# Graph layer: edge messages summed per node, two-layer MLP, residual, layer norm

A Trainium2 kernel in raw Bass, and a series of changes to it. Each change is traced through the code, then its result is given.

Edges are cut into chunks of 640. For the leading counted chunks, the `x` rows enter through count matrices that PE multiplies with `x_parts`. For the others, Pool gathers `x` rows into `xmsg` and `mix` adds them to the edge rows in `gmsg`. Every chunk then becomes a `product`: DVE writes a one-hot in `mark`, PE multiplies into `chunk_ps`, and DVE's `add` puts the window into `agg`. Pool, DVE and PE walk one slot schedule from `plan` and `timeline`, and semaphores such as `mixed`, `marked`, `summed` and `added` order them. At the end `signs` decides through `redo_i` whether a general path recomputes the sums, and the MLP and normalisation follow.

## The inputs

The reference program's inputs, by name, type and shape:

~~~text
x: float32 [12500, 64]
src: int32 [400000]
dst: int32 [400000]
edge_attr_64: float32 [400000, 64]
L0_gnn_W1: float32 [64, 128]
L0_gnn_b1: float32 [128]
L0_gnn_W2: float32 [128, 64]
L0_gnn_b2: float32 [64]
~~~

## The kernel

This version passes the check below. Parts that the changes do not touch are left out, as marked.

~~~python
import math
import numpy as np
from collections import namedtuple
from contextlib import ExitStack
import concourse.bass as bass
from concourse import mybir
P = 128
LN_EPS = 1e-5
PARTS = 3
TOP = 256
CROWS = 88
FINE = 16
RARE = 1e-7
Unit = namedtuple("Unit", "first width nodes block row passes")
Slot = namedtuple("Slot", "group col n width key_cols pieces")
Piece = namedtuple("Piece", "unit at cols opens closes")
def rare_above(mean, cap):
    if mean >= cap:
        return False
    term, total, k = math.exp(-mean + (cap + 1) * math.log(mean) - math.lgamma(cap + 2)), 0.0, cap + 1
    while term > 1e-30:
        total, k = total + term, k + 1
        term *= mean / k
    return total <= RARE
def plan(n_nodes, n_edges, counted, hi):
    before = lambda n: n_edges * math.sqrt(min(n, n_nodes) / n_nodes)
    spread = lambda e: math.sqrt(e * (1 - e / n_edges))
# ... lines 28 to 30 left out
    def runs(n, w):
        d, t = before(n + w) - before(n), 1
        while not rare_above(d, P * t - (FINE - 1)):
            t += 1
        return t
# ... lines 36 to 71 left out
    for g in range(groups):
        low, high = windows[g * P][0], windows[min(at, g * P + P) - 1][0]
        a = math.floor((before(low) - 5.5 * spread(before(low))) / FINE) - 1
        b = math.ceil((before(high) + 5.5 * spread(before(high))) / FINE) + 1
        ranges.append((max(0, a), min(counted // FINE, b)))
    return units, slots, windows, ranges
def within(value, top):
    return value if isinstance(value, int) else value.with_bounds(min_val=0, max_val=top)
def timeline(units, slots, groups, gathered, counted):
    cost = [x.n * (195 + 92 * x.width) + 500 for x in slots]
    S, total = len(slots), sum(cost)
    FIRST, LAST = 90.0, 36.0 + 7.4 * gathered + 1.4 * groups
    begin, run = [], 0
    for c in cost:
        begin.append(FIRST + (LAST - FIRST) * run / total)
        run += c
    chunk = (LAST - 36.0) / gathered
    gathers_at = [[] for _ in range(S + 1)]
    s = 0
    for g in range(5 * gathered):
        while s < S and begin[s] < 36.0 + chunk * g / 5:
            s += 1
        gathers_at[s].append(divmod(g, 5))
    jobs = [(36.0 + chunk * (k + 1.4) + 6.0, "gather", k) for k in range(gathered)]
    jobs += [(70.0 + (LAST - 70.0) * (i + .5) / counted, "count", i) for i in range(counted)]
    jobs.sort()
    jobs_at = [[] for _ in range(S + 1)]
    s = 0
    for place, (_, kind, i) in enumerate(jobs):
        t = jobs[min(place | 1, len(jobs) - 1)][0]
        while s < S and begin[s] < t:
            s += 1
        jobs_at[s].append((place, kind, i))
    return gathers_at, jobs_at
def build(nc, x, src, dst, edge_attr, w1, b1, w2, b2, out):
    f32, i32, i16, bf16 = mybir.dt.float32, mybir.dt.int32, mybir.dt.int16, mybir.dt.bfloat16
    f16 = mybir.dt.float16
    ALU, ACT, AX = mybir.AluOpType, mybir.ActivationFunctionType, mybir.AxisListType
    N, D = x.shape
    E = src.shape[0]
    HID = w1.shape[1]
    TILES = 5
    CHUNK = P * TILES
    NCH = E // CHUNK
    ROWS = NCH // TILES
    ROW = TILES * CHUNK
    RT = TILES * TILES
    CCH = CROWS * TILES
    GCH = NCH - CCH
    COUNTED = CCH * CHUNK
    assert NCH * CHUNK == E and ROWS * TILES == NCH and ROWS <= P
    SHIFT = 6
    WIN = 1 << SHIFT
    NWIN = -(-N // WIN)
    width_of = lambda kind, i: WIN
    HI = -(-N // P)
    LOG_P = P.bit_length() - 1
    FH = 8
    FN = FH * P
    FB = N // FN
    FREST = HI - FB * FH
    LAST = N - (HI - 1) * P
    AGG = max(HI * P, N + WIN)
    assert FB % 2 == 0 and FREST == 2 and FREST * P <= 512
    FINES = ROW // FINE
    CFINE = CROWS * FINES
    UNITS, SLOTS, WINDOWS, RANGES = plan(N, E, COUNTED, HI)
    NU, NS, GROUPS = len(UNITS), len(SLOTS), len(RANGES)
    BLOCKS = UNITS[-1].block + 1
    assert UNITS[-1].first + UNITS[-1].nodes <= N and BLOCKS >= 4 and GROUPS <= P
    SPAN = max(b - a for a, b in RANGES)
    REC = 3 * FINE
    RUN = P // FINE
    PAD = max(0, max(RANGES[r // P][1] + RUN * j + RUN for r, (_, _, j) in enumerate(WINDOWS)) - CFINE)
    assert PAD <= 5 * P
    DENSE = [u for u, x in enumerate(UNITS) if max(x.passes) * P > TOP]
    LIST = GROUPS * P
    BLOCK_UNITS = [[u for u, x in enumerate(UNITS) if x.block == b] for b in range(BLOCKS)]
    BLOCK_ROWS = [sum(UNITS[u].nodes for u in us) for us in BLOCK_UNITS]
    BLOCK_NODE = [UNITS[us[0]].first for us in BLOCK_UNITS]
    UNIT_END = {p.unit: s for s, x in enumerate(SLOTS) for p in x.pieces if p.closes}
    BLOCK_END = [UNIT_END[us[-1]] for us in BLOCK_UNITS]
    PIECES = [(s, k) for s, x in enumerate(SLOTS) for k in range(len(x.pieces))]
    SLOT_PIECES = [sum(len(x.pieces) for x in SLOTS[:s + 1]) for s in range(NS)]
    UNIT_PIECES = {SLOTS[s].pieces[k].unit: n + 1 for n, (s, k) in enumerate(PIECES)}
    BANKS = 3
    GROUP_FIRST = [next(s for s, x in enumerate(SLOTS) if x.group == g) for g in range(GROUPS)]
    GROUP_LAST = [max(s for s, x in enumerate(SLOTS) if x.group == g) for g in range(GROUPS)]
    GATHERS_AT, JOBS_AT = timeline(UNITS, SLOTS, GROUPS, GCH, CCH)
    PLACE = {(kind, i): place for jobs in JOBS_AT for place, kind, i in jobs}
    at_slots = lambda pairs: {s: [g for t, g in pairs if t == s] for s in {t for t, _ in pairs}}
    EARLY_GROUPS = 2
    later = range(EARLY_GROUPS, GROUPS)
    SEARCH_LOAD = at_slots([(max(0, GROUP_FIRST[g] - 18), g) for g in later])
    SEARCH = at_slots([(max(0, GROUP_FIRST[g] - 11), g) for g in later])
    SUBTRACT = at_slots([(max(0, GROUP_FIRST[g] - 5), g) for g in later])
    TURN_TABLE = at_slots([(max(0, GROUP_FIRST[g] - 6), g) for g in later])
    MULTIPLY, TURN_SUMS, ADD_SUMS = {}, {}, {}
    for b in range(BLOCKS):
        s0, s1 = BLOCK_END[b] + 2, (BLOCK_END[b + 1] - 1 if b + 1 < BLOCKS else NS)
        s0, n = min(s0, NS), max(1, s1 - s0)
        for k in range(n):
            MULTIPLY.setdefault(min(s0 + k, NS), []).append((b, HI * k // n, HI * (k + 1) // n))
        to = min(s0 + n + 2, NS)
        while to < NS and any(t in TURN_TABLE for t in range(to, to + 4)):
            to += 1
        TURN_SUMS.setdefault(to, []).append(b)
        ADD_SUMS.setdefault(min(to + 3, NS), []).append(b)
    XC = PARTS * D + 1
    LAG = 2
    AT_REGS = 16
    OSLOTS = 4
    RING = 3
    TABLES = 3
    GSLOTS, XSLOTS, CSLOTS = 10, 3, 6
    edge_v = edge_attr.rearrange("(c p j) f -> c p (j f)", p=P, j=TILES)
    src_v = src.rearrange("(t e) -> t e", t=ROWS)
    dst_v = dst.rearrange("(t e) -> t e", t=ROWS)
    x_v = x[0:(HI - 1) * P, :].rearrange("(h p) f -> p h f", p=P)
    src_c = src.rearrange("(c p j) -> c p j", p=P, j=TILES)
    out_v = out[0:(HI - 1) * P, :].rearrange("(h p) f -> p h f", p=P)
    record_dram = nc.dram_tensor("edge_records", (CFINE + PAD, REC), i16, kind="Internal").ap()
    most_dram = nc.dram_tensor("fine_most", (CFINE,), i16, kind="Internal").ap()
    chunk_dram = nc.dram_tensor("chunk_rows", (2, NCH), i32, kind="Internal").ap()
    with ExitStack() as ctx:
        def sb(name, shape, dt=f32):
            return ctx.enter_context(nc.sbuf_tensor(name, shape, dt))
        def sem(name):
            return ctx.enter_context(nc.semaphore(name))
# ... lines 201 to 206 left out
        zeros_b = sb("zeros_b", [D, 1], bf16)
        lists = sb("lists", [P, AGG])
        agg = lists[0:D, :]
        counts = [sb(f"counts{k}", [P, HI * P], bf16) for k in range(2)]
        x_parts = sb("x_parts", [P, HI * XC], bf16)
        degrees = sb("degrees", [P, BLOCKS])
        over = sb("over", [P, len(DENSE)])
        rel_t = sb("rel_t", [P, NCH * TILES], i16)
        idx_t = sb("idx_t", [P, GCH * TILES], i32)
        idx_redo = sb("idx_redo", [P, TILES], i32)
        cmsg = sb("cmsg", [P, CSLOTS * TILES * D])
        gmsg = sb("gmsg", [P, GSLOTS * TILES * D])
        xmsg = sb("xmsg", [P, XSLOTS * TILES * D])
# ... lines 220 to 262 left out
        XH = HI // 2
# ... lines 264 to 275 left out
        counted_ps = ctx.enter_context(nc.psum_tensor("counted_ps", [P, 2048], f32))
# ... lines 277 to 281 left out
        chunk_ps = [ctx.enter_context(nc.psum_tensor(f"chunk_ps{k}", [P, 512], f32)) for k in range(2)]
        sums_ps = ctx.enter_context(nc.psum_tensor("sums_ps", [P, 512], f32))
        turn_ps = ctx.enter_context(nc.psum_tensor("turn_ps", [P, 512], f32))
        consts_made, lists_made, idents_made = sem("consts_made"), sem("lists_made"), sem("idents_made")
        dst_in, src_in, weights_in, x_in = sem("dst_in"), sem("src_in"), sem("weights_in"), sem("x_in")
        lists_moved, list_read, list_turned, list_kept = (sem("lists_moved"), sem("list_read"), sem("list_turned"),
                                                          sem("list_kept"))
        step, most_made, rel_made, records_made, chunk_made = (sem("step"), sem("most_made"), sem("rel_made"),
                                                               sem("records_made"), sem("chunk_made"))
        src_copied = sem("src_copied")
        turned = {n: sem(f"turned_{n}") for n in ("idx", "rel")}
        taken = {n: sem(f"taken_{n}") for n in ("idx", "rel")}
        most_out, records_out, chunk_out_done, chunk_rows_in = (sem("most_out"), sem("records_out"), sem("chunk_out_done"),
                                                                sem("chunk_rows_in"))
        x_pad, x_ones = sem("x_pad"), sem("x_ones")
        parted = [[sem(f"parted{h}_{k}") for k in range(PARTS)] for h in range(2)]
        rest = [sem("rest0"), sem("rest1")]
        b2_parted, b2_rest = sem("b2_parted"), sem("b2_rest")
        agg_zeroed, degrees_zeroed = sem("agg_zeroed"), sem("degrees_zeroed")
        most_in = [sem("most_in0"), sem("most_in1")]
        searched, run_ready = sem("searched"), sem("run_ready")
        records_in = [sem("records_in0"), sem("records_in1")]
        keys_ready, tables_turned, tables_copied = sem("keys_ready"), sem("tables_turned"), sem("tables_copied")
        slot_made, piece_used, iotas_set = sem("slot_made"), sem("piece_used"), sem("iotas_set")
        unit_kept, unit_checked = sem("unit_kept"), sem("unit_checked")
# ... lines 307 to 324 left out
        TURNED = {"idx": (in_chunk(src_f), [count_ps[0][:, 0:512], count_ps[0][:, 512:1024]], 4),
                  "rel": (in_chunk(rel), [count_ps[1][:, 0:512], count_ps[1][:, 512:1024]], 4)}
        def turns(name):
            _, banks, per = TURNED[name]
            for g, k in enumerate(range(0, RT, per)):
                n = min(per, RT - k)
                yield k, n, banks[g % 2][:, 0:n * ROWS].rearrange("p (k t) -> p k t", k=n)
        NTURNS = {name: len(list(turns(name))) for name in TURNED}
        ADDED = {}
# ... lines 334 to 342 left out
        ALL_ADDED = len(ADDED)
        assert ALL_ADDED == NCH + BLOCKS
        LISTS = 0
# ... lines 346 to 355 left out
        NLISTS = 2 * len(runs_of) + 2
        CONSTS = 9
# ... lines 358 to 361 left out
            def load_gathered(k):
                s = k % GSLOTS
                sp.dma_start(gmsg[:, s * TILES * D:(s + 1) * TILES * D], edge_v[CCH + k]).then_inc(gin[s], 16)
            def load_counted(i):
                s = i % CSLOTS
                sp.dma_start(cmsg[:, s * TILES * D:(s + 1) * TILES * D], edge_v[i]).then_inc(cin[s], 16)
            def load_most(g):
                a, b = RANGES[g]
                if g >= 2:
                    sp.wait_ge(searched, g - 1)
                sp.dma_start(most_b[g % 2][:, 0:b - a],
                             most_dram[a:b].rearrange("(o n) -> o n", o=1).broadcast_to([P, b - a])).then_inc(most_in[g % 2], 16)
# ... lines 374 to 426 left out
            def load_x(b, k):
                sp.dma_start(x_res[k], x_v[:, bass.ds(within(b * FH, (FB - 1) * FH), FH), :]).then_inc(x_res_in[k], 16)
# ... lines 429 to 431 left out
            def store(b, k):
                sp.wait_ge(out_ready, b + 1)
                sp.dma_start(out_v[:, bass.ds(within(b * FH, (FB - 1) * FH), FH), :], outb[k]).then_inc(stored[k], 16)
# ... lines 435 to 450 left out
        def _(pool):
# ... lines 452 to 454 left out
            nc.gpsimd.affine_select(out=ident[:, :], in_=ident[:, :], compare_op=ALU.not_equal, fill=1.0, base=0,
                                    pattern=[[-1, P]], channel_multiplier=1).then_inc(idents_made, 1)
            def iota(to, pattern, base, done):
                nc.gpsimd.iota(to, pattern=pattern, base=base, channel_multiplier=0,
                               allow_small_or_imprecise_dtypes=True).then_inc(done, 1)
# ... lines 460 to 469 left out
            iota(iota_lo[:, :], [[1, P]], 0, consts_made)
            nc.gpsimd.memset(ones_b[:, :], 1.0).then_inc(consts_made, 1)
            nc.gpsimd.memset(zeros_b[:, :], 0.0).then_inc(consts_made, 1)
            nc.gpsimd.memset(eps[:, :], LN_EPS).then_inc(consts_made, 1)
            nc.gpsimd.memset(less_top[:, :], -float(TOP)).then_inc(consts_made, 1)
            nc.gpsimd.memset(zero[:, :], 0.0).then_inc(consts_made, 1)
            nc.gpsimd.memset(ones_f[:, :], 1.0).then_inc(signs_made, 1)
            nc.gpsimd.memset(signs[:, :], 0.0).then_inc(signs_made, 1)
            nc.gpsimd.memset(degrees[:, :], 0.0).then_inc(degrees_zeroed, 1)
            pool.wait_ge(lists_moved, 32)
            nc.gpsimd.memset(x_all[:, (HI - 1) * D:], 0.0).then_inc(x_pad, 1)
            def gather(k, j):
                t = k % XSLOTS
                if k >= XSLOTS and j == 0:
                    pool.wait_ge(mixed, k - XSLOTS + 1)
                at, of = t * TILES + j, k * TILES + j
                pool.indirect_dma_start(xmsg[:, at * D:(at + 1) * D], None, x,
                                        bass.IndirectOffsetOnAxis(ap=idx_t[:, of:of + 1], axis=0)
                                        ).then_inc(gathered[t], 16)
            def mix(k):
                s, t = k % GSLOTS, k % XSLOTS
                pool.wait_ge(gin[s], 16 * (k // GSLOTS + 1))
                pool.wait_ge(gathered[t], 16 * TILES * (k // XSLOTS + 1))
                to = gmsg[:, s * TILES * D:(s + 1) * TILES * D]
                nc.gpsimd.tensor_tensor(to, to, xmsg[:, t * TILES * D:(t + 1) * TILES * D], ALU.add).then_inc(mixed, 1)
            def load_records(g):
                pool.wait_ge(run_ready, g + 1)
                pool.wait_ge(records_out, 32)
                if g >= 2:
                    pool.wait_ge(tables_turned, g - 1)
                pool.indirect_dma_start(records[g % 2][:, :], None, record_dram,
                                        bass.IndirectOffsetOnAxis(ap=run_at[g % 2][:, 0:1], axis=0)
                                        ).then_inc(records_in[g % 2], 16)
            pool.wait_ge(taken["idx"], NTURNS["idx"])
            for s in range(NS + 1):
                for g in SEARCH.get(s - 3, []):
                    load_records(g)
                for k, j in GATHERS_AT[s]:
                    gather(k, j)
                    if j == 1 and k:
                        mix(k - 1)
                    if (k, j) == (2, 4):
                        for g in range(EARLY_GROUPS):
                            load_records(g)
            mix(GCH - 1)
            pool.wait_ge(redo_known, 1)
            redo = pool.value_load(redo_i[0:1, 0:1], min_val=0, max_val=1)
            with pool.If(0 < redo):
                nc.gpsimd.iota(win_start, pattern=[[WIN, NWIN]], base=0, channel_multiplier=0,
                               allow_small_or_imprecise_dtypes=True).then_inc(redo_iota, 1)
                with pool.Fori(32, 32 * NCH + 1, 32) as due:
                    pool.wait_ge(consts_made, CONSTS)
                    pool.wait_ge(redo_in, due)
                    for j in range(TILES):
                        pool.indirect_dma_start(gmsg[:, j * D:(j + 1) * D], None, x,
                                                bass.IndirectOffsetOnAxis(ap=idx_redo[:, j:j + 1], axis=0),
                                                compute_op=ALU.add).then_inc(redo_gathered, 16)
            def normalize(b, k, n=FH, first=False):
                pool.wait_ge(rstd_ready, b + 1)
                if not first:
                    pool.wait_ge(stored[k], b * 8 - 8 * k)
                nc.gpsimd.tensor_tensor(outb[k][:, 0:n, :], cen[k][:, 0:n, :],
                                        rstd[k][:, 0:n].unsqueeze(2).broadcast_to([P, n, D]),
                                        ALU.mult).then_inc(out_ready, 1)
# ... lines 534 to 543 left out
            def part(h, k):
                if k == 0:
                    act.wait_ge(x_in, 32)
                else:
                    act.wait_ge(rest[h], k)
                nc.scalar.copy(x_part(h, k),
                               x_half[h].rearrange("p (h f) -> p h f", h=XH)).then_inc(parted[h][k], 1)
# ... lines 551 to 558 left out
            def copy_tables(g):
                act.wait_ge(tables_turned, g + 1)
                if g >= TABLES:
                    act.wait_ge(slot_made, GROUP_LAST[g - TABLES] + 1)
                nc.scalar.activation(tables[g % TABLES][:, :, :], turn_ps[:, 0:2 * P].unsqueeze(2).broadcast_to([P, 2 * P, 2]),
                                     ACT.Relu, bias=zero[:, 0:1]).then_inc(tables_copied, 1)
# ... lines 565 to 590 left out
            def copy_sums(b):
                n = BLOCK_ROWS[b]
                act.wait_ge(block_summed, b + 1)
                if b >= 1:
                    act.wait_ge(sums_turned, b)
                else:
                    act.wait_ge(degrees_zeroed, 1)
                nc.scalar.copy(degrees[0:n, b:b + 1], sums_ps[0:n, XC - 1:XC])
                nc.scalar.copy(sums[0:n, 0:XC - 1], sums_ps[0:n, 0:XC - 1]).then_inc(sums_copied, 1)
# ... lines 600 to 615 left out
            def relu(b, k, n=FH, first=False):
                act.wait_ge(hid_summed, b + 1)
                if not first:
                    act.wait_ge(y_summed, b - 1)
                nc.scalar.activation(hid[k][:, 0:n * P], count_ps[k][:, 0:n * P], ACT.Relu,
                                     bias=b1_sb[:, 0:1]).then_inc(hid_ready, 1)
            def square(b, k, n=FH):
                act.wait_ge(cen_ready, b + 1)
                nc.scalar.activation(sq[k][:, 0:n, :], cen[k][:, 0:n, :], ACT.Square).then_inc(sq_ready, 1)
            def root(b, k, n=FH):
                act.wait_ge(var_ready, b + 1)
                nc.scalar.activation(std[k][:, 0:n], var[k][:, 0:n], ACT.Sqrt, bias=eps[:, 0:1],
                                     scale=1.0 / D).then_inc(std_ready, 1)
# ... lines 629 to 643 left out
        def _(dve):
            chain = [0]
            def link(ins):
                chain[0] += 1
                ins.then_inc(step, 1)
                dve.wait_ge(step, chain[0])
# ... lines 650 to 652 left out
            nc.vector.scalar_tensor_tensor(out=record_out[:, :, FINE:FINE + FINE // 2].bitcast(f16),
                                           in0=fine(hi_i[0:CROWS, :]), scalar=-float(P), in1=fine(src_i[0:CROWS, :]),
                                           op0=ALU.mult, op1=ALU.add).then_inc(records_made, 1)
            dve.wait_ge(dst_in, 16)
            nc.vector.tensor_reduce(most[:, :], fine(dst_i), axis=AX.X, op=ALU.max).then_inc(most_made, 1)
            nc.vector.scalar_tensor_tensor(out=record_out[:, :, 0:FINE], in0=fine(dst_i[0:CROWS, :]), scalar=float(HI),
                                           in1=fine(hi_i[0:CROWS, :]), op0=ALU.mult, op1=ALU.add).then_inc(records_made, 1)
            link(nc.vector.tensor_reduce(least[:, :], dst_i.rearrange("t (s e) -> t s e", s=TILES), axis=AX.X, op=ALU.min))
            nc.vector.tensor_tensor(rel.rearrange("t (s e) -> t s e", s=TILES), dst_i.rearrange("t (s e) -> t s e", s=TILES),
# ... lines 662 to 666 left out
            dve.wait_ge(most_made, 1)
            link(nc.vector.tensor_reduce(chunk_most[:, :], most[:, :].rearrange("t (s k) -> t s k", s=TILES), axis=AX.X,
                                         op=ALU.max))
            link(nc.vector.tensor_tensor(span_i[:, :], chunk_most[:, :], least[:, :], ALU.subtract))
            nc.vector.tensor_scalar(chunk_out[:, 0, :], span_i[:, :], SHIFT, None, ALU.arith_shift_right).then_inc(chunk_made, 1)
            nc.vector.tensor_copy(chunk_out[:, 1, :], least[:, :]).then_inc(chunk_made, 1)
            dve.wait_ge(idents_made, 2)
            nc.vector.tensor_copy(ident_h[:, :], ident[:, :]).then_inc(idents_made, 1)
            dve.wait_ge(list_turned, 1)
            nc.vector.tensor_copy(node_t[:, :], turn_ps[:, 0:GROUPS]).then_inc(list_kept, 1)
            nc.vector.tensor_scalar(node_key[:, :], turn_ps[:, 0:GROUPS], float(HI), -1.0, ALU.mult,
                                    ALU.add).then_inc(list_kept, 1)
            nc.vector.tensor_copy(run_t[:, :], turn_ps[:, P:P + GROUPS]).then_inc(list_kept, 1)
            dve.wait_ge(list_kept, 3)
            def search(g):
                a, b = RANGES[g]
                dve.wait_ge(most_in[g % 2], 16 * (g // 2 + 1))
                nc.vector.tensor_scalar(less_b[:, 0:b - a], most_b[g % 2][:, 0:b - a], node_t[:, g:g + 1], 0.0, ALU.is_lt,
                                        ALU.add, accum_out=found[g % 2][:, 0:1]).then_inc(searched, 1)
                dve.wait_ge(searched, g + 1)
                if g >= 2:
                    dve.wait_ge(records_in[g % 2], 16 * (g // 2))
                nc.vector.scalar_tensor_tensor(out=run_at[g % 2][:, :], in0=found[g % 2][:, :], scalar=float(a),
                                               in1=run_t[:, g:g + 1], op0=ALU.add, op1=ALU.add).then_inc(run_ready, 1)
            def subtract(g):
                dve.wait_ge(records_in[g % 2], 16 * (g // 2 + 1))
                if g >= 2:
                    dve.wait_ge(tables_turned, g - 1)
                low = records[g % 2][:, :].bitcast(f16).rearrange("p (b k) -> p b k", k=REC)[:, :, 2 * FINE:REC]
                nc.vector.tensor_copy(lows[g % 2][:, :].rearrange("p (b e) -> p b e", e=FINE), low).then_inc(keys_ready, 1)
                of = records[g % 2][:, :].bitcast(f32).rearrange("p (b k) -> p b k", k=REC // 2)[:, :, 0:FINE]
                nc.vector.tensor_scalar(keys[g % 2][:, :].rearrange("p (b e) -> p b e", e=FINE), of, node_key[:, g:g + 1],
                                        float(8 * HI), ALU.subtract, ALU.min).then_inc(keys_ready, 1)
            for g in range(EARLY_GROUPS):
                search(g)
# ... lines 702 to 707 left out
            dve.wait_ge(taken["rel"], NTURNS["rel"])
            dve.wait_ge(agg_zeroed, 1)
            dve.wait_ge(consts_made, CONSTS)
            dve.wait_ge(chunk_rows_in, 32)
            nc.vector.tensor_copy(key_pairs, iota_key[:, :].bitcast(f32)).then_inc(iotas_set, 1)
            nc.vector.tensor_copy(lo_pairs, iota_lo[:, :].bitcast(f32)).then_inc(iotas_set, 1)
            nc.vector.tensor_copy(node_ps, iota_row[:, :]).then_inc(iotas_set, 1)
            dve.wait_ge(iotas_set, 3)
            def mark(place, kind, i):
                c = i if kind == "count" else CCH + i
                if place >= OSLOTS:
                    dve.wait_ge(summed, place - OSLOTS + 1)
                nc.vector.tensor_tensor(
                    onehot[place % OSLOTS][:, :].rearrange("p (j n) -> p j n", j=TILES),
                    node_ps.unsqueeze(1).broadcast_to([P, TILES, WIN]),
                    rel_t[:, c * TILES:(c + 1) * TILES].unsqueeze(2).broadcast_to([P, TILES, WIN]),
                    ALU.is_equal).then_inc(marked, 1)
            JOB = {place: (kind, i) for jobs in JOBS_AT for place, kind, i in jobs}
            at_regs = {kind: [dve.alloc_register(f"at_{kind}{k}") for k in range(AT_REGS)] for kind in ("gather", "count")}
            def add(place):
                kind, i = JOB[place]
                if i % AT_REGS == 0:
                    c, upto = (i, CCH) if kind == "count" else (CCH + i, NCH)
                    n = min(AT_REGS, upto - c)
                    dve.load(at_regs[kind][0:n], least_row[:, c:c + n])
                at = dve.snap(at_regs[kind][i % AT_REGS], min_val=0, max_val=N - 1)
                number = ADDED["chunk", place]
                dve.wait_ge(summed, min(place | 1, NCH - 1) + 1)
                if number > 1:
                    dve.wait_ge(added, number - 1)
                w = width_of(kind, i)
                to = agg[:, bass.ds(at, w)]
                nc.vector.tensor_tensor(to, to, chunk_ps[place // 2 % 2][0:D, place % 2 * WIN:place % 2 * WIN + w], ALU.add).then_inc(added, 1)
            def add_sums(b):
                number, n, first = ADDED["block", b], BLOCK_ROWS[b], BLOCK_NODE[b]
                dve.wait_ge(sums_turned, b + 1)
                dve.wait_ge(added, number - 1)
                to = agg[:, first:first + n]
                nc.vector.tensor_tensor(to, to, turn_ps[0:D, 256:256 + n], ALU.add).then_inc(added, 1)
            def make_slot(s):
                slot = SLOTS[s]
                n, w = slot.n, slot.key_cols
                dve.wait_ge(tables_copied, slot.group + 1)
                if s >= RING:
                    dve.wait_ge(piece_used, SLOT_PIECES[s - RING])
                table = tables[slot.group % TABLES]
                nc.vector.tensor_tensor(
                    oh_lo[s % RING][:, 0:n * P].rearrange("p (k n o) -> p k n o", k=n, o=2),
                    lo_ps.rearrange("p (n o) -> p n o", o=2).unsqueeze(1).broadcast_to([P, n, P // 2, 2]),
                    table[:, P + slot.col:P + slot.col + n, :].unsqueeze(2).broadcast_to([P, n, P // 2, 2]), ALU.is_equal)
                nc.vector.tensor_tensor(
                    oh_key[s % RING][:, 0:n * w].rearrange("p (k n o) -> p k n o", k=n, o=2),
                    key_ps[:, 0:w].rearrange("p (n o) -> p n o", o=2).unsqueeze(1).broadcast_to([P, n, w // 2, 2]),
                    table[:, slot.col:slot.col + n, :].unsqueeze(2).broadcast_to([P, n, w // 2, 2]),
                    ALU.is_equal).then_inc(slot_made, 1)
            def take_part(h, k):
                dve.wait_ge(parted[h][k], 1)
                left = x_half[h].rearrange("p (h f) -> p h f", h=XH)
                nc.vector.tensor_tensor(left, left, x_part(h, k), ALU.subtract).then_inc(rest[h], 1)
            for s in range(NS + 1):
                for place, kind, i in JOBS_AT[s]:
                    mark(place, kind, i)
                    if place >= LAG:
                        add(place - LAG)
                if s == NS:
                    for place in range(NCH - LAG, NCH):
                        add(place)
                for g in SEARCH.get(s, []):
                    search(g)
# ... lines 777 to 784 left out
                    dve.wait_ge(b2_parted, k + 1)
                    nc.vector.tensor_tensor(b2_sb[:, :], b2_sb[:, :], b2_parts[:, k, :], ALU.subtract).then_inc(b2_rest, 1)
                if s < NS:
                    make_slot(s)
            dve.wait_ge(unit_kept, NU)
            dve.wait_ge(unit_checked, len(DENSE))
            dve.wait_ge(sums_copied, BLOCKS)
            dve.wait_ge(signs_made, 2)
            nc.vector.tensor_reduce(signs[:, 0:1], degrees[:, :], axis=AX.X, op=ALU.add).then_inc(signs_made, 1)
            nc.vector.tensor_reduce(signs[:, 1:2], over[:, :], axis=AX.X, op=ALU.max).then_inc(signs_made, 1)
            nc.vector.tensor_reduce(signs[96:97, 2:3], extra_row, axis=AX.X, op=ALU.max).then_inc(signs_made, 1)
            dve.wait_ge(signs_summed, 1)
            nc.vector.tensor_scalar(signs_row[:, 0:1], sums_ps[0:1, 256:257], float(COUNTED), None,
                                    ALU.not_equal).then_inc(redo_step, 1)
            nc.vector.tensor_reduce(signs_row[:, 1:2], sums_ps[0:1, 257:259], axis=AX.X, op=ALU.add).then_inc(redo_step, 1)
            dve.wait_ge(redo_step, 2)
            nc.vector.tensor_tensor(signs_row[:, 2:3], signs_row[:, 0:1], signs_row[:, 1:2], ALU.add).then_inc(redo_step, 1)
            dve.wait_ge(redo_step, 3)
            nc.vector.tensor_scalar(redo_i[:, :], signs_row[:, 2:3], 1.0, None, ALU.min).then_inc(redo_known, 1)
            dve.wait_ge(redo_known, 1)
            redo = dve.value_load(redo_i[0:1, 0:1], min_val=0, max_val=1)
            more = dve.alloc_register("extra_windows")
            extra_regs, least_regs = [dve.alloc_register("extra")], [dve.alloc_register("least")]
            with dve.If(0 < redo):
                dve.wait_ge(added, ALL_ADDED)
                nc.vector.memset(agg[:, :], 0.0).then_inc(redo_done, 1)
                dve.wait_ge(redo_done, 1)
# ... lines 812 to 832 left out
            def center(b, k, n=FH):
                dve.wait_ge(y_summed, b + 1)
                dve.wait_ge(x_res_in[k], b * 8 + (16 - 8 * k) if n == FH else b * 8 + 32)
                y = chunk_ps[k][:, 0:n * D].rearrange("p (h f) -> p h f", h=n)
                nc.vector.tensor_tensor(res[k][:, 0:n, :], y, x_res[k][:, 0:n, :], ALU.add).then_inc(res_ready, 1)
                dve.wait_ge(res_ready, b + 1)
                nc.vector.tensor_reduce(tot[k][:, 0:n], res[k][:, 0:n, :], axis=AX.X, op=ALU.add).then_inc(tot_ready, 1)
                dve.wait_ge(tot_ready, b + 1)
                nc.vector.scalar_tensor_tensor(
                    out=cen[k][:, 0:n, :], in0=tot[k][:, 0:n].unsqueeze(2).broadcast_to([P, n, D]),
                    scalar=-1.0 / D, in1=res[k][:, 0:n, :], op0=ALU.mult, op1=ALU.add).then_inc(cen_ready, 1)
            def variance(b, k, n=FH):
                dve.wait_ge(sq_ready, b + 1)
                nc.vector.tensor_reduce(var[k][:, 0:n], sq[k][:, 0:n, :], axis=AX.X, op=ALU.add).then_inc(var_ready, 1)
            def invert(b, k, n=FH):
                dve.wait_ge(std_ready, b + 1)
                nc.vector.reciprocal(rstd[k][:, 0:n], std[k][:, 0:n]).then_inc(rstd_ready, 1)
            def recenter(b, k, n=FH):
                dve.wait_ge(out_ready, b - 1)
                center(b, k, n)
# ... lines 853 to 867 left out
        def _(pe):
            pe.wait_ge(idents_made, 2)
            def turn(name):
                flat, _, _ = TURNED[name]
                for g, (k, n, ps) in enumerate(turns(name)):
                    if g >= 2:
                        pe.wait_ge(taken[name], g - 1)
                    for i in range(n):
                        s, j = divmod(k + i, TILES)
                        tr = nc.tensor.transpose(ps[:, i, :], flat[0:ROWS, s, j, :], ident[0:ROWS, 0:ROWS])
                    tr.then_inc(turned[name], 1)
# ... lines 879 to 887 left out
            def turn_table(g, added_sums=0):
                pe.wait_ge(keys_ready, 2 * g + 2)
                pe.wait_ge(idents_made, 3)
                if g:
                    pe.wait_ge(tables_copied, g)
                if added_sums:
                    pe.wait_ge(added, added_sums)
                nc.tensor.transpose(turn_ps[:, 0:P], keys[g % 2][:, :], ident[:, :])
                nc.tensor.matmul(turn_ps[:, P:2 * P], lows[g % 2][:, :], ident_h[:, :], start=True, stop=True).then_inc(tables_turned, 1)
            for g in range(EARLY_GROUPS):
                turn_table(g)
            pe.wait_ge(taken["rel"], NTURNS["rel"])
            pe.wait_ge(taken["idx"], NTURNS["idx"])
            def product(place, kind, i):
                if kind == "count":
                    s = i % CSLOTS
                    rows_at = cmsg[:, s * TILES * D:(s + 1) * TILES * D]
                    pe.wait_ge(cin[s], 16 * (i // CSLOTS + 1))
                else:
                    s = i % GSLOTS
                    rows_at = gmsg[:, s * TILES * D:(s + 1) * TILES * D]
                    pe.wait_ge(mixed, i + 1)
                if place >= 4:
                    pe.wait_ge(added, ADDED["chunk", place // 2 * 2 - 3])
                pe.wait_ge(marked, place + 1)
                w = width_of(kind, i)
                for j in range(TILES):
                    mm = nc.tensor.matmul(chunk_ps[place // 2 % 2][0:D, place % 2 * WIN:place % 2 * WIN + w], rows_at[:, j * D:(j + 1) * D],
                                          onehot[place % OSLOTS][:, j * w:(j + 1) * w], start=(j == 0),
                                          stop=(j == TILES - 1))
                mm.then_inc(summed, 1)
            def count_slot(s):
                slot = SLOTS[s]
                pe.wait_ge(slot_made, s + 1)
                for piece in slot.pieces:
                    u = piece.unit
                    if piece.opens and u >= BANKS:
                        pe.wait_ge(unit_kept, u - BANKS + 1)
                        if u - BANKS in DENSE:
                            pe.wait_ge(unit_checked, DENSE.index(u - BANKS) + 1)
                    for k, col in enumerate(piece.cols):
                        n = piece.at + k
                        mm = nc.tensor.matmul(unit_ps[u % BANKS][:, col:col + slot.key_cols],
                                              oh_lo[s % RING][:, n * P:(n + 1) * P],
                                              oh_key[s % RING][:, n * slot.key_cols:(n + 1) * slot.key_cols],
                                              start=(piece.opens and k == 0), stop=False, skip_group_check=True)
                    mm.then_inc(piece_used, 1)
            def multiply(b, h0, h1):
                n = BLOCK_ROWS[b]
                if h0 == 0:
                    for h in range(2):
                        pe.wait_ge(parted[h][PARTS - 1], 1)
                    pe.wait_ge(x_ones, 1)
                    pe.wait_ge(unit_kept, BLOCK_UNITS[b][-1] + 1)
                    if b:
                        pe.wait_ge(sums_copied, b)
                for h in range(h0, h1):
                    mm = nc.tensor.matmul(sums_ps[0:n, 0:XC], counts[b % 2][:, h * P:h * P + n],
                                          x_parts[:, h * XC:(h + 1) * XC], start=(h == 0), stop=(h == HI - 1))
                if h1 == HI:
                    mm.then_inc(block_summed, 1)
            def turn_sums(b, tables_due):
                n = BLOCK_ROWS[b]
                pe.wait_ge(sums_copied, b + 1)
                pe.wait_ge(tables_copied, tables_due)
                if b:
                    pe.wait_ge(added, ADDED["block", b - 1])
                for k in range(PARTS):
                    mm = nc.tensor.matmul(turn_ps[0:D, 256:256 + n], sums[0:n, k * D:(k + 1) * D], ident[0:n, 0:n],
                                          start=(k == 0), stop=(k == PARTS - 1))
                mm.then_inc(sums_turned, 1)
            tables_due, last_turned = EARLY_GROUPS, None
            for s in range(NS + 1):
                for job in JOBS_AT[s]:
                    product(*job)
                late = {b for b, _, _ in MULTIPLY.get(s, [])}
                for b in TURN_SUMS.get(s, []):
                    if b not in late:
                        turn_sums(b, tables_due)
                        last_turned = b
                for g in TURN_TABLE.get(s, []):
                    turn_table(g, 0 if last_turned is None else ADDED["block", last_turned])
                    tables_due = g + 1
                if s < NS:
                    count_slot(s)
                for b, h0, h1 in MULTIPLY.get(s, []):
                    multiply(b, h0, h1)
                for b in TURN_SUMS.get(s, []):
                    if b in late:
                        turn_sums(b, tables_due)
            pe.wait_ge(weights_in, 64)
            pe.wait_ge(added, ALL_ADDED)
            pe.wait_ge(unit_kept, NU)
            pe.wait_ge(signs_made, 5)
            nc.tensor.matmul(sums_ps[0:1, 256:259], ones_f[:, :], signs[:, :], start=True, stop=True).then_inc(signs_summed, 1)
            pe.wait_ge(redo_known, 1)
            redo = pe.value_load(redo_i[0:1, 0:1], min_val=0, max_val=1)
            more = pe.alloc_register("extra_windows_pe")
            extra_reg = [pe.alloc_register("extra_pe")]
            with pe.If(0 < redo):
                pe.reg_mov(more, 1)
                with pe.Fori(0, NCH) as c:
# ... lines 990 to 992 left out
                    with pe.Fori(0, extra + 1) as w:
                        pe.wait_ge(redo_marked, pe.snap(more, min_val=1, max_val=NCH * NWIN))
                        for j in range(TILES):
                            mm = nc.tensor.matmul(chunk_ps[0][0:D, 0:WIN], gmsg[:, j * D:(j + 1) * D],
                                                  onehot[0][:, j * WIN:(j + 1) * WIN], start=(j == 0), stop=(j == TILES - 1))
                        mm.then_inc(redo_summed, 1)
                        pe.reg_add(more, more, 1)
                pe.wait_ge(redo_done, NCH + 1)
                nc.tensor.matmul(sums_ps[:, 0:1], ones_b[:, :], ones_b[:, 0:1], start=True, stop=True)
            def hidden(b, k, n=FH, first=False):
                if not first:
                    pe.wait_ge(hid_ready, b - 1)
                for o in range(0, n * P, 512):
                    m = min(512, n * P - o)
                    mm = nc.tensor.matmul(count_ps[k][:, o:o + m], w1_sb[:, :], agg[:, bass.ds(within(b * FN + o, AGG - m), m)],
                                          start=True, stop=True)
                mm.then_inc(hid_summed, 1)
# ... lines 1010 to 1035 left out
INPUTS = ["x", "src", "dst", "edge_attr_64", "L0_gnn_W1", "L0_gnn_b1", "L0_gnn_W2", "L0_gnn_b2"]
def kernel(**inputs):
# ... lines 1038 to 1041 left out
    for name in INPUTS:
        a = np.ascontiguousarray(inputs[name])
        arrays[f"in_{name}"] = a
        args.append(nc.dram_tensor(f"in_{name}", a.shape, mybir.dt.from_np(a.dtype), kind="ExternalInput").ap())
    shape = inputs["x"].shape
    args.append(nc.dram_tensor("out_nodes", shape, mybir.dt.float32, kind="ExternalOutput").ap())
# ... lines 1048 to 1051 left out
~~~

## The check

Each version is built for the chip and then run in the instruction-level simulator with its race detector on. The run must end, and the outputs must be finite and agree with the reference within bounds. A version can fail by a data race (a PSUM bank conflict among them), a semaphore race, a deadlock, NaN or inf, wrong values, a read of memory that it has not written, or a refusal by the build. The simulator fills memory that was never written with NaN and refuses most reads of bytes that still belong to an earlier tile.

## Change 1, to the kernel above

~~~diff
--- before.py
+++ after.py
@@ -506,12 +506,9 @@
                     load_records(g)
                 for k, j in GATHERS_AT[s]:
                     gather(k, j)
-                    if j == 1 and k:
-                        mix(k - 1)
                     if (k, j) == (2, 4):
                         for g in range(EARLY_GROUPS):
                             load_records(g)
-            mix(GCH - 1)
             pool.wait_ge(redo_known, 1)
             redo = pool.value_load(redo_i[0:1, 0:1], min_val=0, max_val=1)
             with pool.If(0 < redo):
~~~

The change removes both calls of `mix` on Pool, the one in the slot loop and the one after it, and leaves its definition in place. Two things are to be checked: whether `mixed` still reaches the counts that `gather` and `product` wait for, and whether the rows gathered into `xmsg` are added into `gmsg` before `product` reads it.

`mix` holds the only printed `.then_inc(mixed, 1)`. With both calls gone its body is never traced, so `mixed` stays 0. `product` issues `pe.wait_ge(mixed, i + 1)` for a gathered job, which is 1 for job 0. `gather` issues `pool.wait_ge(mixed, k - XSLOTS + 1)` when `j == 0`, which is also 1 at k = 3, since `XSLOTS` is 3. Neither wait can be met.

The rows in `xmsg` reach `gmsg` only through the `tensor_tensor` in `mix`, so `gmsg` keeps bare edge rows. That is a second fault, but PE reads none of those rows, because its wait on `mixed` stands ahead of the five matmuls.

Call p the place of gathered job 0. PE stops there with `summed` at p. `add(p)` on DVE needs `min(place | 1, NCH - 1) + 1`, which is more than p, so DVE cannot pass it. Pool stands at `gather(3, 0)`. PE and Pool wait for an increment no instruction makes, DVE waits for PE, and the program cannot end.

Verdict: it deadlocks.

Result: the version deadlocked.

~~~text
DeadlockException: Deadlock detected!
simulate(): machine quiescent with 8 timeline(s) still parked — deadlock:
  The program has branches, so an instruction said to be still to come may never run.
  Core 0: PE is stuck at I-19913 (EventSemaphore, just before kernel.py:912): mixed (Sem175) is 0 and must be >= 1. Nothing found on this core adds to it.
  Core 0: PL is stuck at I-1603 (RegisterMove, just before kernel.py:486): mixed (Sem175) is 0 and must be >= 1. Nothing found on this core adds to it.
  Core 0: SP is stuck at I-97 (DMACopy, kernel.py:364): summed (Sem177) is 0 and must be >= 1. PE I-19918 (Matmult, kernel.py:912) would add 1, but comes 5 instructions after I-19913, where PE is stuck; 624 more instructions would add to it.
[cut]
~~~

## Change 2, to the kernel above

~~~diff
--- before.py
+++ after.py
@@ -8,7 +8,7 @@
 LN_EPS = 1e-5
 PARTS = 3
 TOP = 256
-CROWS = 88
+CROWS = 90
 FINE = 16
 RARE = 1e-7
 Unit = namedtuple("Unit", "first width nodes block row passes")
@@ -75,6 +75,18 @@
         b = math.ceil((before(high) + 5.5 * spread(before(high))) / FINE) + 1
         ranges.append((max(0, a), min(counted // FINE, b)))
     return units, slots, windows, ranges
+def narrow_chunks(n_nodes, n_edges, chunk, wide, most):
+    before = lambda n: n_edges * math.sqrt(min(n, n_nodes) / n_nodes)
+    count = 0
+    while count < most:
+        at = chunk * (count + 1)
+        node = math.ceil(n_nodes * ((at + 5.5 * math.sqrt(at * (1 - at / n_edges))) / n_edges) ** 2)
+        mean = before(node + wide) - before(node + 1)
+        tail = mean - chunk
+        if tail <= 0 or math.exp(-tail * tail / (2 * mean)) > RARE:
+            break
+        count += 1
+    return count
 def within(value, top):
     return value if isinstance(value, int) else value.with_bounds(min_val=0, max_val=top)
 def timeline(units, slots, groups, gathered, counted):
@@ -123,7 +135,9 @@
     SHIFT = 6
     WIN = 1 << SHIFT
     NWIN = -(-N // WIN)
-    width_of = lambda kind, i: WIN
+    SLIM = WIN // 2
+    NARROW_ROWS = narrow_chunks(N, E, CHUNK, SLIM, CCH) // TILES
+    width_of = lambda kind, i: SLIM if kind == "count" and i < NARROW_ROWS * TILES else WIN
     HI = -(-N // P)
     LOG_P = P.bit_length() - 1
     FH = 8
@@ -210,7 +224,7 @@
         counts = [sb(f"counts{k}", [P, HI * P], bf16) for k in range(2)]
         x_parts = sb("x_parts", [P, HI * XC], bf16)
         degrees = sb("degrees", [P, BLOCKS])
-        over = sb("over", [P, len(DENSE)])
+        over = sb("over", [P, len(DENSE) + TILES])
         rel_t = sb("rel_t", [P, NCH * TILES], i16)
         idx_t = sb("idx_t", [P, GCH * TILES], i32)
         idx_redo = sb("idx_redo", [P, TILES], i32)
@@ -288,7 +302,7 @@
                                                           sem("list_kept"))
         step, most_made, rel_made, records_made, chunk_made = (sem("step"), sem("most_made"), sem("rel_made"),
                                                                sem("records_made"), sem("chunk_made"))
-        src_copied = sem("src_copied")
+        src_copied, wide_seen = sem("src_copied"), sem("wide_seen")
         turned = {n: sem(f"turned_{n}") for n in ("idx", "rel")}
         taken = {n: sem(f"taken_{n}") for n in ("idx", "rel")}
         most_out, records_out, chunk_out_done, chunk_rows_in = (sem("most_out"), sem("records_out"), sem("chunk_out_done"),
@@ -297,7 +311,7 @@
         parted = [[sem(f"parted{h}_{k}") for k in range(PARTS)] for h in range(2)]
         rest = [sem("rest0"), sem("rest1")]
         b2_parted, b2_rest = sem("b2_parted"), sem("b2_rest")
-        agg_zeroed, degrees_zeroed = sem("agg_zeroed"), sem("degrees_zeroed")
+        agg_zeroed, degrees_zeroed, over_zeroed = sem("agg_zeroed"), sem("degrees_zeroed"), sem("over_zeroed")
         most_in = [sem("most_in0"), sem("most_in1")]
         searched, run_ready = sem("searched"), sem("run_ready")
         records_in = [sem("records_in0"), sem("records_in1")]
@@ -476,6 +490,7 @@
             nc.gpsimd.memset(ones_f[:, :], 1.0).then_inc(signs_made, 1)
             nc.gpsimd.memset(signs[:, :], 0.0).then_inc(signs_made, 1)
             nc.gpsimd.memset(degrees[:, :], 0.0).then_inc(degrees_zeroed, 1)
+            nc.gpsimd.memset(over[:, len(DENSE):], 0.0).then_inc(over_zeroed, 1)
             pool.wait_ge(lists_moved, 32)
             nc.gpsimd.memset(x_all[:, (HI - 1) * D:], 0.0).then_inc(x_pad, 1)
             def gather(k, j):
@@ -670,6 +685,9 @@
             link(nc.vector.tensor_tensor(span_i[:, :], chunk_most[:, :], least[:, :], ALU.subtract))
             nc.vector.tensor_scalar(chunk_out[:, 0, :], span_i[:, :], SHIFT, None, ALU.arith_shift_right).then_inc(chunk_made, 1)
             nc.vector.tensor_copy(chunk_out[:, 1, :], least[:, :]).then_inc(chunk_made, 1)
+            dve.wait_ge(over_zeroed, 1)
+            nc.vector.tensor_scalar(over[0:NARROW_ROWS, len(DENSE):], span_i[0:NARROW_ROWS, :], float(SLIM), None,
+                                    ALU.is_ge).then_inc(wide_seen, 1)
             dve.wait_ge(idents_made, 2)
             nc.vector.tensor_copy(ident_h[:, :], ident[:, :]).then_inc(idents_made, 1)
             dve.wait_ge(list_turned, 1)
@@ -717,10 +735,11 @@
                 c = i if kind == "count" else CCH + i
                 if place >= OSLOTS:
                     dve.wait_ge(summed, place - OSLOTS + 1)
+                w = width_of(kind, i)
                 nc.vector.tensor_tensor(
-                    onehot[place % OSLOTS][:, :].rearrange("p (j n) -> p j n", j=TILES),
-                    node_ps.unsqueeze(1).broadcast_to([P, TILES, WIN]),
-                    rel_t[:, c * TILES:(c + 1) * TILES].unsqueeze(2).broadcast_to([P, TILES, WIN]),
+                    onehot[place % OSLOTS][:, 0:TILES * w].rearrange("p (j n) -> p j n", j=TILES),
+                    node_ps[:, 0:w].unsqueeze(1).broadcast_to([P, TILES, w]),
+                    rel_t[:, c * TILES:(c + 1) * TILES].unsqueeze(2).broadcast_to([P, TILES, w]),
                     ALU.is_equal).then_inc(marked, 1)
             JOB = {place: (kind, i) for jobs in JOBS_AT for place, kind, i in jobs}
             at_regs = {kind: [dve.alloc_register(f"at_{kind}{k}") for k in range(AT_REGS)] for kind in ("gather", "count")}
@@ -788,6 +807,7 @@
                     make_slot(s)
             dve.wait_ge(unit_kept, NU)
             dve.wait_ge(unit_checked, len(DENSE))
+            dve.wait_ge(wide_seen, 1)
             dve.wait_ge(sums_copied, BLOCKS)
             dve.wait_ge(signs_made, 2)
             nc.vector.tensor_reduce(signs[:, 0:1], degrees[:, :], axis=AX.X, op=ALU.add).then_inc(signs_made, 1)
~~~

The change gives leading counted chunks `SLIM`-wide windows, records wide spans in added `over` columns, and raises `CROWS` to 90. Two things are to be checked: whether every narrow chunk whose span reaches `SLIM` sets `redo_i` through an `over` ordered by `over_zeroed` and `wide_seen`, and whether `mark`, `product` and `add` use one width and layout in `onehot` and `chunk_ps`.

`SLIM` is 32, and `width_of` returns it for counted i below `NARROW_ROWS * TILES`: rows 0 to `NARROW_ROWS - 1`, five chunks each. `span_i[0:NARROW_ROWS, :]` covers exactly those chunks. A one-hot of columns 0 to 31 loses an edge only if its offset from `least` is 32 or more, so the span is too, and `ALU.is_ge` writes 1.0. DVE waits for `over_zeroed` before these flags and for `wide_seen` before the reduce. The row maximum goes through `signs[:, 1:2]` and the ones matmul into `redo_i`, capped at 1. Every loss is seen.

`mark`, `product` and `add` each take `w = width_of(kind, i)`. `mark` fills `0:TILES * w` as five blocks of w, and `product` reads `j * w:(j + 1) * w`, so nothing stale is read. Both PSUM accesses begin at `place % 2 * WIN` and span w; partners start at 0 and 64, so they stay disjoint. `add` waits for both partners, and `product` for the `add` of place `place // 2 * 2 - 3`, last user of that bank. Width and layout agree.

Verdict: it passes the check.

Result: the version passed the check.

## Change 3, on top of change 2

~~~diff
--- before.py
+++ after.py
@@ -92,7 +92,7 @@
 def timeline(units, slots, groups, gathered, counted):
     cost = [x.n * (195 + 92 * x.width) + 500 for x in slots]
     S, total = len(slots), sum(cost)
-    FIRST, LAST = 90.0, 36.0 + 7.4 * gathered + 1.4 * groups
+    FIRST, LAST = 90.0, 36.0 + 7.2 * gathered + 1.4 * groups
     begin, run = [], 0
     for c in cost:
         begin.append(FIRST + (LAST - FIRST) * run / total)
@@ -186,11 +186,8 @@
         s0, n = min(s0, NS), max(1, s1 - s0)
         for k in range(n):
             MULTIPLY.setdefault(min(s0 + k, NS), []).append((b, HI * k // n, HI * (k + 1) // n))
-        to = min(s0 + n + 2, NS)
-        while to < NS and any(t in TURN_TABLE for t in range(to, to + 4)):
-            to += 1
-        TURN_SUMS.setdefault(to, []).append(b)
-        ADD_SUMS.setdefault(min(to + 3, NS), []).append(b)
+        TURN_SUMS.setdefault(min(s0 + n + 2, NS), []).append(b)
+        ADD_SUMS.setdefault(min(s0 + n + 5, NS), []).append(b)
     XC = PARTS * D + 1
     LAG = 2
     AT_REGS = 16
@@ -980,11 +977,9 @@
             for s in range(NS + 1):
                 for job in JOBS_AT[s]:
                     product(*job)
-                late = {b for b, _, _ in MULTIPLY.get(s, [])}
                 for b in TURN_SUMS.get(s, []):
-                    if b not in late:
-                        turn_sums(b, tables_due)
-                        last_turned = b
+                    turn_sums(b, tables_due)
+                    last_turned = b
                 for g in TURN_TABLE.get(s, []):
                     turn_table(g, 0 if last_turned is None else ADDED["block", last_turned])
                     tables_due = g + 1
@@ -992,9 +987,6 @@
                     count_slot(s)
                 for b, h0, h1 in MULTIPLY.get(s, []):
                     multiply(b, h0, h1)
-                for b in TURN_SUMS.get(s, []):
-                    if b in late:
-                        turn_sums(b, tables_due)
             pe.wait_ge(weights_in, 64)
             pe.wait_ge(added, ALL_ADDED)
             pe.wait_ge(unit_kept, NU)
~~~

The change fixes the `TURN_SUMS` and `ADD_SUMS` slots without regard to `TURN_TABLE`, issues every `turn_sums` before the slot's `multiply`, and retunes `LAST`. Two things are to be checked: whether each block's last `multiply` precedes its `turn_sums` on PE, at slot `NS` too, and whether DVE can reach the `add_sums` that `turn_table` awaits without needing later PE work.

For the last block, whose last unit closes in slot `NS - 1`, `s0` is `NS`, so its `multiply` and its `TURN_SUMS` entry share slot `NS`. PE now calls `turn_sums` first. That waits for `sums_copied`, `copy_sums` waits for `block_summed`, and only the `multiply` behind raises it. This is a fault, but in the final slot.

`turn_sums(b)` stands at T = `s0 + n + 2` and `add_sums(b)` at T + 3. `TURN_TABLE` slots come from `GROUP_FIRST`, and with the `while` gone nothing keeps one, G, out of T to T + 2. There PE waits for `added` at `ADDED["block", last_turned]`, the count of `add_sums(b)`.

Call p the next place. Partners share a slot, so p is even, and `summed` is p. Where slots G + 1 to T + 3 hold two pairs, DVE at place p + 2 runs `add(p)`, which needs `summed` at p + 2. Product p stands behind `turn_table` on PE; `add_sums(b)` stands behind `add(p)` and `add(p + 1)` on DVE. Each waits for the other, before slot `NS` is reached.

Verdict: it deadlocks.

Result: the version deadlocked.

~~~text
DeadlockException: Deadlock detected!
simulate(): machine quiescent with 9 timeline(s) still parked — deadlock:
  Core 0: DVE waits for PE, PE waits for DVE.
  The program has branches, so an instruction said to be still to come may never run.
  Core 0: DVE is stuck at I-12218 (EventSemaphore, just before kernel.py:756): summed (Sem179) is 184 and must be >= 186. PE I-24948 (Matmult, kernel.py:932) would add 1, but comes 18 instructions after I-24926, where PE is stuck; 440 more instructions would add to it.
  Core 0: PE is stuck at I-24926 (Matmult, kernel.py:912): added (Sem180) is 190 and must be >= 193. DVE I-12219 (TensorTensor, kernel.py:756) would add 1, but comes 2 instructions after I-12218, where DVE is stuck; 486 more instructions would add to it.
[cut]
~~~
